# Last FFN projection moved from split float32r operands to plain float32, with its remainder blocks, weight group and semaphore counts removed

A Trainium2 kernel in raw Bass, reviewed for correctness before it was run.

## The reference

~~~python
import numpy as np
import jax
import jax.numpy as jnp
def _softmax(x, axis=-1):
    return jax.nn.softmax(x, axis=axis)
def _gelu(x):
    return jax.nn.gelu(x, approximate=True)
def _silu(x):
    return jax.nn.silu(x)
def _sigmoid(x):
    return jax.nn.sigmoid(x)
def _layernorm(x, axis=-1, eps=1e-05):
    m = jnp.mean(x, axis=axis, keepdims=True)
    v = jnp.var(x, axis=axis, keepdims=True)
    return (x - m) / jnp.sqrt(v + eps)
def _scatter_add(tgt, idx, src, axis=0):
    return tgt.at[idx].add(src)
def _segment_sum(src, seg, n):
    return jax.ops.segment_sum(src, seg, n)
kernel_name = 'mk_seq_postln_d1_jaxref_r8_b71119'
def setup_inputs(seed: int=0):
    np.random.seed(seed)
    _w = jnp.asarray
    def _L0_attn_setup():
        import jax, jax.numpy as jnp
        import numpy as np
        HID = 128
        NH = 16
        HD = HID // NH
        RANK = 16
        B, L = (2, 256)
        key = jax.random.key(seed)
        ks = jax.random.split(key, 9)
        s = 0.02
        return {'x': jax.random.normal(ks[0], (B, L, HID), dtype=jnp.float32), 'Wq': jax.random.normal(ks[1], (HID, HID), dtype=jnp.float32) * s, 'Wk': jax.random.normal(ks[2], (HID, HID), dtype=jnp.float32) * s, 'Wv': jax.random.normal(ks[3], (HID, HID), dtype=jnp.float32) * s, 'Wg': jax.random.normal(ks[4], (HID, HID), dtype=jnp.float32) * s, 'Wgk1': jax.random.normal(ks[5], (HID, RANK), dtype=jnp.float32) * s, 'Wgk2': jax.random.normal(ks[6], (RANK, HID), dtype=jnp.float32) * s, 'bgk2': jnp.zeros((HID,), dtype=jnp.float32), 'gamma': jnp.ones((HID,), dtype=jnp.float32), 'beta': jnp.zeros((HID,), dtype=jnp.float32), 'Wout': jax.random.normal(ks[7], (HID, HID), dtype=jnp.float32) * s}
    _L0_attn_in = _L0_attn_setup()
    def _L0_ffn_setup():
        import jax, jax.numpy as jnp
        import numpy as np
        D_IN, D_HID = (128, 512)
        def _ternary(key, shape):
            return jax.random.randint(key, shape, -1, 2).astype(jnp.float32)
        def _tlin(x, w, s):
            return jnp.einsum('bsi,oi->bso', x, w) * s
        key = jax.random.key(seed)
        ks = jax.random.split(key, 12)
        inv = lambda fan: 1.0 / np.sqrt(fan).astype(np.float32)
        return {'x': jax.random.normal(ks[0], (4, 256, D_IN), dtype=jnp.float32), 'w1_w': _ternary(ks[1], (D_HID, D_IN)), 'w1_s': jax.random.uniform(ks[2], (D_HID,), dtype=jnp.float32) * inv(D_IN), 'w2_w': _ternary(ks[3], (D_HID, D_IN)), 'w2_s': jax.random.uniform(ks[4], (D_HID,), dtype=jnp.float32) * inv(D_IN), 'h1_w': _ternary(ks[5], (D_HID, D_HID)), 'h1_s': jax.random.uniform(ks[6], (D_HID,), dtype=jnp.float32) * inv(D_HID), 'h2_w': _ternary(ks[7], (D_HID, D_HID)), 'h2_s': jax.random.uniform(ks[8], (D_HID,), dtype=jnp.float32) * inv(D_HID), 'w3_w': _ternary(ks[9], (D_IN, D_HID)), 'w3_s': jax.random.uniform(ks[10], (D_IN,), dtype=jnp.float32) * inv(D_HID)}
    _L0_ffn_in = _L0_ffn_setup()
    _d = {'L0_attn_x': _L0_attn_in['x'], 'L0_attn_Wq': _L0_attn_in['Wq'], 'L0_attn_Wk': _L0_attn_in['Wk'], 'L0_attn_Wv': _L0_attn_in['Wv'], 'L0_attn_Wg': _L0_attn_in['Wg'], 'L0_attn_Wgk1': _L0_attn_in['Wgk1'], 'L0_attn_Wgk2': _L0_attn_in['Wgk2'], 'L0_attn_bgk2': _L0_attn_in['bgk2'], 'L0_attn_gamma': _L0_attn_in['gamma'], 'L0_attn_beta': _L0_attn_in['beta'], 'L0_attn_Wout': _L0_attn_in['Wout'], 'L0_ffn_w1_w': _L0_ffn_in['w1_w'], 'L0_ffn_w1_s': _L0_ffn_in['w1_s'], 'L0_ffn_w2_w': _L0_ffn_in['w2_w'], 'L0_ffn_w2_s': _L0_ffn_in['w2_s'], 'L0_ffn_h1_w': _L0_ffn_in['h1_w'], 'L0_ffn_h1_s': _L0_ffn_in['h1_s'], 'L0_ffn_h2_w': _L0_ffn_in['h2_w'], 'L0_ffn_h2_s': _L0_ffn_in['h2_s'], 'L0_ffn_w3_w': _L0_ffn_in['w3_w'], 'L0_ffn_w3_s': _L0_ffn_in['w3_s']}
    _x0 = _d['L0_attn_x']
    _d['L0_attn_x'] = jax.random.normal(jax.random.fold_in(jax.random.key(seed), 1), (4, 512, 128), dtype=_x0.dtype)
    del _x0
    return _d
def reference(L0_attn_x, L0_attn_Wq, L0_attn_Wk, L0_attn_Wv, L0_attn_Wg, L0_attn_Wgk1, L0_attn_Wgk2, L0_attn_bgk2, L0_attn_gamma, L0_attn_beta, L0_attn_Wout, L0_ffn_w1_w, L0_ffn_w1_s, L0_ffn_w2_w, L0_ffn_w2_s, L0_ffn_h1_w, L0_ffn_h1_s, L0_ffn_h2_w, L0_ffn_h2_s, L0_ffn_w3_w, L0_ffn_w3_s):
    def _L0_attn_ref(x, Wq, Wk, Wv, Wg, Wgk1, Wgk2, bgk2, gamma, beta, Wout):
        import jax, jax.numpy as jnp
        import numpy as np
        HID = 128
        NH = 16
        HD = HID // NH
        RANK = 16
        B, L = (2, 256)
        Bb, Ll, Hid = x.shape
        H, Dh = (NH, HD)
        q = (x @ Wq).reshape(Bb, Ll, H, Dh)
        k = (x @ Wk).reshape(Bb, Ll, H, Dh)
        v = (x @ Wv).reshape(Bb, Ll, H, Dh)
        gk = (jax.nn.log_sigmoid(x @ Wgk1 @ Wgk2 + bgk2) / 16.0).reshape(Bb, Ll, H, Dh)
        qT = jnp.transpose(q, (1, 0, 2, 3))
        kT = jnp.transpose(k, (1, 0, 2, 3))
        vT = jnp.transpose(v, (1, 0, 2, 3))
        gT = jnp.transpose(gk, (1, 0, 2, 3))
        def step(state, inp):
            qt, kt, vt, gt = inp
            gate = jnp.exp(gt)
            state = state * gate[..., None] + vt[..., None] * kt[..., None, :]
            out_t = jnp.einsum('bhvk,bhk->bhv', state, qt)
            return (state, out_t)
        state0 = jnp.zeros((Bb, H, Dh, Dh), dtype=x.dtype)
        _, outs = jax.lax.scan(step, state0, (qT, kT, vT, gT))
        out = jnp.transpose(outs, (1, 0, 2, 3)).reshape(Bb, Ll, Hid)
        mu = out.mean(-1, keepdims=True)
        var = out.var(-1, keepdims=True)
        out = (out - mu) / jnp.sqrt(var + 1e-05) * gamma + beta
        out = out * jax.nn.silu(x @ Wg)
        return out @ Wout
    def _L0_ffn_ref(x, w1_w, w1_s, w2_w, w2_s, h1_w, h1_s, h2_w, h2_s, w3_w, w3_s):
        import jax, jax.numpy as jnp
        import numpy as np
        D_IN, D_HID = (128, 512)
        def _ternary(key, shape):
            return jax.random.randint(key, shape, -1, 2).astype(jnp.float32)
        def _tlin(x, w, s):
            return jnp.einsum('bsi,oi->bso', x, w) * s
        h = jax.nn.silu(_tlin(x, w1_w, w1_s)) * _tlin(x, w2_w, w2_s)
        h = jax.nn.gelu(_tlin(h, h1_w, h1_s), approximate=False)
        h = jax.nn.gelu(_tlin(h, h2_w, h2_s), approximate=False)
        return _tlin(h, w3_w, w3_s)
    x = L0_attn_x
    x = _layernorm(x + _L0_attn_ref(x, L0_attn_Wq, L0_attn_Wk, L0_attn_Wv, L0_attn_Wg, L0_attn_Wgk1, L0_attn_Wgk2, L0_attn_bgk2, L0_attn_gamma, L0_attn_beta, L0_attn_Wout), axis=-1)
    x = _layernorm(x + _L0_ffn_ref(x, L0_ffn_w1_w, L0_ffn_w1_s, L0_ffn_w2_w, L0_ffn_w2_s, L0_ffn_h1_w, L0_ffn_h1_s, L0_ffn_h2_w, L0_ffn_h2_s, L0_ffn_w3_w, L0_ffn_w3_s), axis=-1)
    return x
_drawn_inputs = setup_inputs
def setup_inputs(seed=0):
    import zlib
    import numpy as np
    out = dict(_drawn_inputs(seed))
    spreads = {'L0_attn_bgk2': (0.0, 2.0), 'L0_attn_gamma': (1.0, 0.6), 'L0_attn_beta': (0.0, 2.0)}
    factors = {'L0_attn_Wgk1': 64.0,
     'L0_attn_Wgk2': 64.0,
     'L0_ffn_w1_w': 8.0,
     'L0_ffn_w1_s': 8.0,
     'L0_ffn_w2_w': 8.0,
     'L0_ffn_w2_s': 8.0,
     'L0_ffn_h1_w': 8.0,
     'L0_ffn_h1_s': 8.0,
     'L0_ffn_h2_w': 8.0,
     'L0_ffn_h2_s': 8.0,
     'L0_ffn_w3_w': 8.0,
     'L0_ffn_w3_s': 8.0}
    for name, (base, spread) in spreads.items():
        noise = np.random.default_rng([zlib.crc32(name.encode()), seed]).standard_normal(out[name].shape)
        drawn = base * np.exp(spread * noise) if base else spread * noise
        out[name] = jnp.asarray(drawn.astype(out[name].dtype))
    for name, factor in factors.items():
        out[name] = (out[name] * factor).astype(out[name].dtype)
    return out
~~~

## The kernel before

This version passed the check below.

Parts that the change does not touch are left out, as marked.

~~~python
from contextlib import ExitStack
import concourse.bass as bass
from concourse import mybir
P = 128
F32 = mybir.dt.float32
F32R = mybir.dt.float32r
ALU = mybir.AluOpType
ACT = mybir.ActivationFunctionType
EPS = 1e-5
GATE_SCALE = 1.0 / 16.0
SILU_SET, GELU_SET = "silu_and_others", "gelu_and_others"
def gla_ffn_kernel(nc, x, xT0, proj, gk1T, gk2, bias, cols, Wout, w12T, hT, w3T, out):
    B, L, HID = x.shape
    RANK = gk1T.shape[0]
    D_HID = w12T.shape[2]
    HEADS = 16
    DH = HID // HEADS
    TILES = L // P
    OB = D_HID // P
    assert HID == P and L == 512 and DH == 8 and OB == 4
    with ExitStack() as ctx:
        def sb(name, shape, dt=F32):
            return ctx.enter_context(nc.sbuf_tensor(name, shape, dt))
        def sem(name):
            return ctx.enter_context(nc.semaphore(name))
        def arena(name, nbytes, *tensors):
            base = -(-nc.sbuf_base // 32) * 32
            slab = sb(name, [P, nbytes // 4])
            return [nc.alloc_sbuf_tensor_at(n, shape, dt, offset=base + off) for n, shape, dt, off in tensors]
        ROW = L * 4
        x_hi, x_lo, f1_hi, f1_lo = arena(
            "place_f1", 2 * B * ROW, ("x_hi", [P, B, L], F32R, 0), ("x_lo", [P, B, L], F32R, B * ROW),
            ("f1_hi", [P, OB, L], F32R, 0), ("f1_lo", [P, OB, L], F32R, OB * ROW))
        h_raw, f2_hi, f2_lo = arena(
            "place_f2", 2 * OB * ROW, ("h_raw", [P, 2, OB, D_HID], F32, 0),
            ("f2_hi", [P, OB, L], F32R, 0), ("f2_lo", [P, OB, L], F32R, OB * ROW))
        w12_raw, w3_raw, out_tok = arena(
            "place_out", B * ROW, ("w12_raw", [P, 2, D_HID], F32, 0), ("w3_raw", [P, OB, HID], F32, 2 * ROW),
            ("out_tok", [P, B, TILES, HID], F32, 0))
        rep_f, xT0_raw, y = arena(
            "place_y", 4 * ROW, ("rep_f", [P, DH, P], F32, 0), ("xT0_raw", [P, L], F32, 3 * ROW), ("y", [P, 4, L], F32, 0))
        x_tok = sb("x_tok", [P, B, TILES, HID])
        proj_raw = sb("proj_raw", [P, 4, HID])
        proj_hi = sb("proj_hi", [P, 5, HID], F32R)
        proj_lo = sb("proj_lo", [P, 5, HID], F32R)
        wgk1T = sb("wgk1T", [RANK, HID])
        bias_row = sb("bias_row", [1, HID])
# ... lines 48 to 51 left out
        wout_beta = sb("wout_beta", [P, HID])
        VECS = 4 * OB + 3
        vec_cols = sb("vec_cols", [P, VECS])
        scales = vec_cols[:, 0:4 * OB].rearrange("p (n o) -> p n o", o=OB)
        w3_col, gamma_col, beta_col = (vec_cols[:, 4 * OB + n:4 * OB + n + 1] for n in range(3))
        w12_hi = sb("w12_hi", [P, 2, D_HID], F32R)
        w12_lo = sb("w12_lo", [P, 2, D_HID], F32R)
        h_hi = sb("h_hi", [P, 2, OB, D_HID], F32R)
        h_lo = sb("h_lo", [P, 2, OB, D_HID], F32R)
        w3_hi = sb("w3_hi", [P, OB, HID], F32R)
        w3_lo = sb("w3_lo", [P, OB, HID], F32R)
        ident = sb("ident", [P, P])
        center = sb("center", [P, P])
        rep = sb("rep", [P, DH, P], F32R)
        lo_sums = sb("lo_sums", [P, 6])
        lo_any = sb("lo_any", [P, 6])
        lo_flag = sb("lo_flag", [1, 1], mybir.dt.int32)
        ones = sb("ones", [P, 1])
        half_neg = sb("half_neg", [P, TILES])
        eps = sb("eps", [P, TILES])
        kv_tok = sb("kv_tok", [P, B, TILES, 2 * HID])
        q_hi = sb("q_hi", [P, B, L], F32R)
        q_lo = sb("q_lo", [P, B, L], F32R)
        silu_g = sb("silu_g", [P, B, L])
        z_a, x2_hi, x2_lo = arena(
# ... lines 77 to 91 left out
        SLOTS = 3
# ... lines 93 to 100 left out
        A = [ctx.enter_context(nc.psum_tensor(f"att{i}", [P, L], F32)) for i in range(4)]
        F = [ctx.enter_context(nc.psum_tensor(f"ffn{i}", [P, L], F32)) for i in range(4)]
# ... lines 103 to 116 left out
        consts_ready = sem("consts_ready")
        rep_ready = sem("rep_ready")
        ones_row_ready = sem("ones_row_ready")
        proj_hi_ready = sem("proj_hi_ready")
        proj_lo_ready = sem("proj_lo_ready")
        gk12_ready = sem("gk12_ready")
        w12_hi_loaded = sem("w12_hi_loaded")
        h1_hi_loaded = sem("h1_hi_loaded")
        h2_hi_loaded = sem("h2_hi_loaded")
        w3_hi_loaded = sem("w3_hi_loaded")
        wT_lo_ready = sem("wT_lo_ready")
        lo_summed = sem("lo_summed")
        lo_any_ready = sem("lo_any_ready")
        lo_count_ready = sem("lo_count_ready")
        lo_flag_ready = sem("lo_flag_ready")
        wout_beta_ready = sem("wout_beta_ready")
        beta_part_ready = sem("beta_part_ready")
        beta_part_added = sem("beta_part_added")
        xT_ready = sem("xT_ready")
# ... lines 136 to 201 left out
        def tile(j):
            return slice(j * P, (j + 1) * P)
        def flat(t):
            return t.rearrange("p a d -> p (a d)")
        weight_groups = [(flat(w12_raw[:]), flat(w12_hi[:]), flat(w12_lo[:]), (w12_loaded, w12_hi_loaded))]
        for n in range(OB):
            pair = slice(2 * (n % 2), 2 * (n % 2) + 2)
            weight_groups.append((flat(h_raw[:, n // 2, pair]), flat(h_hi[:, n // 2, pair]),
                                  flat(h_lo[:, n // 2, pair]), ((h1_loaded, h1_hi_loaded), (h2_loaded, h2_hi_loaded))[n // 2]))
        weight_groups.append((flat(w3_raw[:]), flat(w3_hi[:]), flat(w3_lo[:]), (w3_loaded, w3_hi_loaded)))
        WG = len(weight_groups)
        ALL_BLOCKS = [(layer, o) for layer in range(3) for o in range(OB)]
        ON_POOL = [(0, 0), (0, 1), (0, 2), (1, 0), (1, 1)]
        ON_DVE = [n for n in ALL_BLOCKS if n not in ON_POOL]
        hidden = ((f1_hi, f1_lo), (f2_hi, f2_lo), (f1_hi, f1_lo))
        def rested(b, layer, o):
            side, order = (pool_rested, ON_POOL) if (layer, o) in ON_POOL else (dve_rested, ON_DVE)
            return side, len(order) * b + order.index((layer, o)) + 1
        def out_bank(layer, o):
            return F[((2 * o + 1) % 4, o, (o + 2) % 4)[layer]]
        def full_block(layer, o):
            if (layer, o) not in ON_POOL:
                return out_bank(layer, o)[:]
            return full[:, o % SLOTS]
# ... lines 226 to 229 left out
        HALVES = (slice(0, L // 2), slice(L // 2, L))
        LAST_W3 = (F[2], F[3])
        LAST_Y = (A[0], A[1])
        X_BANK = (None, F[0], F[1], F[2])
        Z_BANK = (A[3], F[3], F[0], F[1])
        KV_BANKS = ((A[1], A[2]), (F[3], F[2]), (F[3], F[2]), (F[3], F[2]))
        Q_BANK = (A[0], F[0], F[0], F[0])
        G_BANK = (F[1], F[2], F[3], F[0])
        U_ON_DVE, LATER_U_ON_DVE = (2, 3), 1
        block = ctx.enter_context(nc.Block())
        @block.sync
        def _(sp):
            sp.dma_start(xT0_raw[:], xT0).then_inc(xT0_loaded, 16)
            sp.dma_start(proj_raw[:, 0:2], proj[:, 0:2]).then_inc(kv_w_loaded, 16)
            sp.dma_start(wgk1T[:], gk1T).then_inc(gk_loaded, 16)
            sp.dma_start(wgk2[:], gk2).then_inc(gk_loaded, 16)
            sp.dma_start(bias_row[:], bias).then_inc(gk_loaded, 16)
            sp.dma_start(proj_raw[:, 2:4], proj[:, 2:4]).then_inc(qg_w_loaded, 16)
            sp.dma_start(x_tok[:, 1], x_rows[1]).then_inc(x_loaded[1], 16)
            sp.dma_start(w12_raw[:], w12T).then_inc(w12_loaded, 16)
            for b in range(2, B):
                sp.dma_start(x_tok[:, b], x_rows[b]).then_inc(x_loaded[b], 16)
            sp.dma_start(h_raw[:, 0], hT[:, 0]).then_inc(h1_loaded, 16)
            sp.dma_start(vec_cols[:], cols).then_inc(vecs_loaded, 16)
            sp.dma_start(wout[:], Wout).then_inc(wout_loaded, 16)
            sp.dma_start(h_raw[:, 1], hT[:, 1]).then_inc(h2_loaded, 16)
            sp.dma_start(w3_raw[:], w3T).then_inc(w3_loaded, 16)
            sp.dma_start(x_tok[:, 0], x_rows[0]).then_inc(x_loaded[0], 16)
            def store_out(b):
                sp.wait_ge(out_ready, TILES * (b + 1) + 1)
                sp.dma_start(out_rows[b], out_tok[:, b]).then_inc(out_stored, 16)
            with sp.Fori(0, B - 1) as b:
                store_out(b)
            for h in range(2):
                pair = slice(2 * h, 2 * h + 2)
                sp.wait_ge(out_ready, TILES * (B - 1) + 2 * (h + 1) + 1)
                sp.dma_start(out_rows[B - 1][:, pair], out_tok[:, B - 1, pair]).then_inc(out_stored, 16)
            sp.wait_ge(out_stored, 16 * (B + 1))
        @block.gpsimd
        def _(pool):
            nc.gpsimd.memset(ident[:], 0.0).then_inc(consts_zero, 1)
            nc.gpsimd.memset(rep_f[:], 0.0).then_inc(consts_zero, 1)
            nc.gpsimd.memset(center[:], -1.0 / P).then_inc(consts_zero, 1)
            pool.wait_ge(consts_zero, 1)
            nc.gpsimd.affine_select(out=ident[:], in_=ident[:], compare_op=ALU.not_equal, fill=1.0, base=0,
                                    pattern=[[-1, P]], channel_multiplier=1).then_inc(consts_ready, 1)
            nc.gpsimd.memset(ones_row[:].bitcast(F32), 1.0).then_inc(ones_row_ready, 1)
            pool.wait_ge(consts_zero, 2)
            rep_v = rep_f[:].rearrange("p k (h v) -> p k h v", v=DH)
            nc.gpsimd.affine_select(out=rep_v, in_=rep_v, compare_op=ALU.not_equal, fill=1.0, base=0,
# ... lines 280 to 283 left out
            nc.gpsimd.memset(ones[:], 1.0).then_inc(consts_ready, 1)
            pool.wait_ge(consts_zero, 3)
            nc.gpsimd.affine_select(out=center[:], in_=center[:], compare_op=ALU.not_equal, fill=1.0 - 1.0 / P, base=0,
                                    pattern=[[-1, P]], channel_multiplier=1).then_inc(consts_ready, 1)
            pool.wait_ge(consts_ready, 6)
            def outer_products(b, tiles):
                for j in tiles:
# ... lines 291 to 300 left out
            def sum_over_k(b, ks):
                for k in ks:
                    pool.wait_ge(y_ready, DH * b + k + 1)
                    if k == 1:
                        if not (isinstance(b, int) and b == 0):
                            pool.wait_ge(oT_ready, b)
                        first = y[:, 0]
                    else:
                        pool.wait_ge(summed, (DH - 3) * b + k - 1)
                        first = o_acc[:]
                    nc.gpsimd.tensor_tensor(o_acc[:], first, y[:, k % 4], ALU.add).then_inc(summed, 1)
            def rstd_of(b, var, var_ready, rstd, rstd_ready):
                pool.wait_ge(var_ready, b + 1)
                nc.gpsimd.tensor_tensor(rstd[:], var[:], half_neg[:], ALU.pow).then_inc(rstd_ready, 1)
            def o_rstd_of(b):
# ... lines 316 to 318 left out
            def e_rstd_of(b):
                rstd_of(b, e_var, e_var_ready, e_rstd, e_rstd_ready)
                pool.wait_ge(e_rstd_ready, b + 1)
                pool.wait_ge(e_minus_ready, b + 1)
                pool.wait_ge(out_ready, TILES * b + 1)
                nc.gpsimd.tensor_tensor(e_shift[:], e_minus[:], e_rstd[:], ALU.mult).then_inc(e_shift_ready, 1)
            def rest(b, layer, o):
                if layer == 0:
                    pool.wait_ge(f1_hi_ready, OB * b + o + 1)
                    pool.wait_ge(f1_ready, OB * b + o + 1)
                else:
                    pool.wait_ge(gelu_ready, 2 * OB * b + OB * (layer - 1) + o + 1)
                hi, lo = hidden[layer]
                nc.gpsimd.tensor_tensor(lo[:, o], full_block(layer, o), hi[:, o].bitcast(F32),
                                        ALU.subtract).then_inc(pool_rested, 1)
            def weight_lo(n):
                raw, hi, lo, (raw_loaded, hi_loaded) = weight_groups[n]
                pool.wait_ge(raw_loaded, 16)
                pool.wait_ge(hi_loaded, 16)
                nc.gpsimd.tensor_tensor(lo, raw, hi.bitcast(F32), ALU.subtract).then_inc(wT_lo_ready, 1)
            def first_layer(b, follows):
# ... lines 340 to 353 left out
            def ffn_middle(b, f, follows):
                if follows:
                    sum_over_k(b + 1, range(3, DH - 2))
                rest(b, 1, 0)
                rest(b, 1, 1)
                if f is not None:
                    e_rstd_of(f)
            pool.dma_start(w12_hi[:], w12T).then_inc(w12_hi_loaded, 16)
            pool.dma_start(h_hi[:, 0], hT[:, 0]).then_inc(h1_hi_loaded, 16)
            pool.dma_start(h_hi[:, 1], hT[:, 1]).then_inc(h2_hi_loaded, 16)
            pool.dma_start(w3_hi[:], w3T).then_inc(w3_hi_loaded, 16)
            outer_products(0, [j for j in range(TILES) if j not in U_ON_DVE])
            weight_lo(0)
            weight_lo(1)
            sum_over_k(0, (1,))
            weight_lo(2)
            sum_over_k(0, (2,))
            weight_lo(3)
            sum_over_k(0, (3,))
            weight_lo(4)
            sum_over_k(0, (4, 5))
            weight_lo(5)
            attention_end(0, (1, 2), True)
            first_layer(0, True)
            ffn_middle(0, None, True)
            with pool.Fori(0, B - 2) as i:
                attention_end(i + 1, (2,), True)
                first_layer(i + 1, True)
                ffn_middle(i + 1, i, True)
            attention_end(B - 1, (), False)
            first_layer(B - 1, False)
            ffn_middle(B - 1, B - 2, False)
            for h in range(2):
                pair = slice(2 * h, 2 * h + 2)
                pool.wait_ge(e_var_ready, B + h)
                nc.gpsimd.tensor_tensor(e_rstd[:, pair], e_var[:, pair], half_neg[:, pair],
                                        ALU.pow).then_inc(e_rstd_ready, 1)
                pool.wait_ge(e_rstd_ready, B + h)
                pool.wait_ge(e_minus_ready, B + h)
                pool.wait_ge(out_ready, TILES * (B - 1) + 1)
                nc.gpsimd.tensor_tensor(e_shift[:, pair], e_minus[:, pair], e_rstd[:, pair],
                                        ALU.mult).then_inc(e_shift_ready, 1)
        @block.tensor
        def _(pe):
# ... lines 398 to 403 left out
            def transpose_x(b):
                pe.wait_ge(x_loaded[b], 16)
                for j in range(TILES):
                    last = nc.tensor.transpose(X_BANK[b][:, tile(j)], x_tok[:, b, j, :], ident[:])
                last.then_inc(xT_ready, 1)
            def project_kv(b):
                if b == 0:
# ... lines 411 to 466 left out
            def transpose_u(b, k):
# ... lines 468 to 478 left out
                for j in range(TILES):
                    last = nc.tensor.transpose(A[2 + k % 2][:, tile(j)], u_tok[:, j, k], ident[:])
                last.then_inc(uT_ready, 1)
            def transpose_o(b):
                pe.wait_ge(o_ready, b + 1)
                for j in range(TILES):
                    last = nc.tensor.transpose(A[2][:, tile(j)], o_acc[:, tile(j)], ident[:])
                last.then_inc(oT_ready, 1)
            def center_o(b):
                pe.wait_ge(o_ready, b + 1)
                nc.tensor.matmul(A[3][:], center[:], o_acc[:], start=True, stop=True).then_inc(centered, 1)
            def project_beta(b):
                pe.wait_ge(silu_g_ready, b + 1)
                pe.wait_ge(wout_beta_ready, 1)
                for j in range(TILES):
                    last = nc.tensor.matmul(G_BANK[b][:, tile(j)], silu_g[:, b, tile(j)], wout_beta[:],
                                            start=True, stop=True)
                last.then_inc(beta_part_ready, 1)
            def project_out(b):
                pe.wait_ge(gated, b + 1)
                for j in range(TILES):
                    last = nc.tensor.matmul(A[0][:, tile(j)], og[:, tile(j)], wout[:], start=True, stop=True)
                last.then_inc(r_ready, 1)
            def transpose_x2(b):
                for j in range(TILES):
                    pe.wait_ge(x2_ready, TILES * b + j + 1)
                    last = nc.tensor.transpose(A[1][:, tile(j)], x2[:, j], ident[:])
                last.then_inc(x2T_ready, 1)
            def bank_read(b, layer, o):
                if layer == 0:
                    pe.wait_ge(f1_ready, OB * b + o + 1)
                else:
                    pe.wait_ge(gelu_ready, 2 * OB * b + OB * (layer - 1) + o + 1)
                if (layer, o) not in ON_POOL:
                    pe.wait_ge(*rested(b, layer, o))
            def ffn_in(b, o, with_lo):
                if o == 0:
                    pe.wait_ge(x2_hi_ready, b + 1)
                    if isinstance(b, int) and b == 0:
                        pe.wait_ge(beta_part_added, B)
                if o == 1:
                    pe.wait_ge(yT_ready, b + 1)
                if o >= 2:
                    pe.wait_ge(silu_a_ready, OB * b + o - 1)
                for n, ready in ((0, a_ready), (1, b_ready)):
# ... lines 524 to 531 left out
                    nc.tensor.matmul(bank[:], w12_hi[:, n, tile(o)], x2_lo[:], start=False,
                                     stop=True).then_inc(ready, 1)
            def ffn_hidden(b, layer, o, with_lo):
                src_hi = hidden[layer - 1][0]
                bank = out_bank(layer, o)
# ... lines 537 to 542 left out
                for c in range(OB):
                    if layer == 1:
                        pe.wait_ge(f1_hi_ready, OB * b + c + 1)
                    else:
                        pe.wait_ge(gelu_hi_ready, 2 * OB * b + c + 1)
                    nc.tensor.matmul(bank[:], h_hi[:, layer - 1, c, tile(o)], src_hi[:, c],
                                     start=(c == 0), stop=False)
                    if with_lo:
                        nc.tensor.matmul(bank[:], h_lo[:, layer - 1, c, tile(o)], src_hi[:, c],
                                         start=False, stop=False)
            def ffn_hidden_rest(b, layer, o):
                for c in range(OB):
                    pe.wait_ge(*rested(b, layer - 1, c))
                    last = nc.tensor.matmul(out_bank(layer, o)[:], h_hi[:, layer - 1, c, tile(o)],
                                            hidden[layer - 1][1][:, c], start=False, stop=(c == OB - 1))
                last.then_inc(hid_ready, 1)
            def ffn_out_hi(b, with_lo):
                bank_read(b, 2, 0)
                for c in range(OB):
                    pe.wait_ge(gelu_hi_ready, 2 * OB * b + OB + c + 1)
                    nc.tensor.matmul(W3_BANK[:], w3_hi[:, c], f1_hi[:, c], start=(c == 0), stop=False)
                    if with_lo:
                        nc.tensor.matmul(W3_BANK[:], w3_lo[:, c], f1_hi[:, c], start=False, stop=False)
            def ffn_out_rest(b):
                for c in range(OB):
                    pe.wait_ge(*rested(b, 2, c))
                    last = nc.tensor.matmul(W3_BANK[:], w3_hi[:, c], f1_lo[:, c], start=False, stop=(c == OB - 1))
                last.then_inc(w3_ready, 1)
            def last_out(with_lo):
                b = B - 1
                for h, half in enumerate(HALVES):
                    bank_read(b, 2, h)
                    for c in range(OB):
                        pe.wait_ge(gelu_hi_ready, 2 * OB * b + OB + c + 1)
                        nc.tensor.matmul(LAST_W3[h][:, half], w3_hi[:, c], f1_hi[:, c, half], start=(c == 0), stop=False)
                        if with_lo:
                            nc.tensor.matmul(LAST_W3[h][:, half], w3_lo[:, c], f1_hi[:, c, half], start=False, stop=False)
                    for c in range(OB):
                        pe.wait_ge(*rested(b, 2, c))
                        last = nc.tensor.matmul(LAST_W3[h][:, half], w3_hi[:, c], f1_lo[:, c, half], start=False,
                                                stop=(c == OB - 1))
                    last.then_inc(w3_ready, 1)
                for h in range(2):
                    pe.wait_ge(yT_ready, b + 2 + h)
                    for j in (2 * h, 2 * h + 1):
                        last = nc.tensor.transpose(LAST_Y[h][:, tile(j)], yT[:, tile(j)], ident[:])
                    last.then_inc(y_tok_ready, 1)
            def transpose_y(b):
                pe.wait_ge(yT_ready, b + 2)
                for j in range(TILES):
                    last = nc.tensor.transpose(Y_BANK[:, tile(j)], yT[:, tile(j)], ident[:])
                last.then_inc(y_tok_ready, 1)
            def count_lo():
                pe.wait_ge(lo_any_ready, 1)
                pe.wait_ge(y_ready, DH)
                for n in range(WG):
                    last = nc.tensor.matmul(A[1][0:1, 0:1], lo_any[:, n:n + 1], ones[:], start=(n == 0),
                                            stop=(n == WG - 1))
                last.then_inc(lo_count_ready, 1)
            def first_layer(b, f, with_lo, follows):
                if follows:
                    transpose_u(b + 1, 0)
# ... lines 605 to 618 left out
            def step(a, f, with_lo, follows):
# ... lines 620 to 638 left out
                ffn_hidden(f, 2, 0, with_lo)
                project_out(a)
                ffn_hidden_rest(f, 2, 0)
                ffn_hidden(f, 2, 1, with_lo)
                ffn_hidden_rest(f, 2, 1)
                ffn_hidden(f, 2, 2, with_lo)
                ffn_hidden_rest(f, 2, 2)
                ffn_hidden(f, 2, 3, with_lo)
                ffn_hidden_rest(f, 2, 3)
                ffn_out_hi(f, with_lo)
                transpose_x2(a)
                ffn_out_rest(f)
                first_layer(a, f, with_lo, follows)
            def rows(with_lo):
                transpose_x2(0)
                first_layer(0, None, with_lo, True)
                with pe.Fori(0, B - 2) as i:
                    step(i + 1, i, with_lo, True)
                step(B - 1, B - 2, with_lo, False)
                for layer in (1, 2):
                    for o in range(OB):
                        ffn_hidden(B - 1, layer, o, with_lo)
                        ffn_hidden_rest(B - 1, layer, o)
                last_out(with_lo)
            pe.wait_ge(gk_loaded, 48)
            nc.tensor.matmul(A[3][:, P:2 * P], wgk1T[:], wgk2[:], start=True, stop=True).then_inc(gk12_ready, 1)
            project_kv(0)
            project_z(0)
            project_q(0)
            pe.wait_ge(consts_ready, 1)
            transpose_x(1)
            transpose_u(0, 0)
            transpose_u(0, 1)
# ... lines 672 to 699 left out
            project_g(2)
            project_out(0)
            project_g(3)
            project_beta(1)
            project_beta(2)
            project_beta(3)
            count_lo()
            pe.wait_ge(lo_flag_ready, 1)
            exact = pe.value_load(lo_flag[0:1, 0:1], min_val=0, max_val=1)
            with pe.If(exact):
                rows(False)
            with pe.Else():
                rows(True)
        @block.scalar
        def _(act):
            def round_x(b):
                if b == 0:
                    act.wait_ge(xT0_loaded, 16)
                    nc.scalar.copy(x_hi[:, 0], xT0_raw[:]).then_inc(x_hi_ready, 1)
                else:
                    act.wait_ge(xT_ready, b)
                    nc.scalar.copy(x_hi[:, b], X_BANK[b][:]).then_inc(x_hi_ready, 1)
            def copy_kv(b):
                for pair in range(2):
# ... lines 724 to 729 left out
            def log_part(b):
# ... lines 731 to 735 left out
                act.wait_ge(z_abs_ready, b + 1)
                nc.scalar.activation(z, z, ACT.Exp, scale=-1.0).then_inc(z_exp_ready, 1)
                act.wait_ge(z_exp_ready, b + 1)
                nc.scalar.activation(z, z, ACT.Ln, bias=1.0).then_inc(z_ln_ready, 1)
# ... lines 740 to 745 left out
            def fold_beta():
                act.wait_ge(wout_loaded, 16)
                act.wait_ge(vecs_loaded, 16)
                nc.scalar.activation(wout_beta[:], wout[:], ACT.Identity, scale=beta_col).then_inc(wout_beta_ready, 1)
            def keep_x2(b):
                act.wait_ge(x2_ready, TILES * (b + 1))
# ... lines 752 to 757 left out
            def ffn_silu(b, o):
                act.wait_ge(a_ready, OB * b + o + 1)
                if o >= SLOTS:
                    act.wait_ge(f1_ready, OB * b + o - SLOTS + 1)
                    if (0, o - SLOTS) in ON_POOL:
                        act.wait_ge(*rested(b, 0, o - SLOTS))
                nc.scalar.activation(full[:, o % SLOTS], F[(2 * o) % 4][:], ACT.Silu,
                                     scale=scales[:, 0, o:o + 1]).then_inc(silu_a_ready, 1)
            def ffn_round(b, o):
                act.wait_ge(f1_ready, OB * b + o + 1)
                nc.scalar.copy(f1_hi[:, o], full_block(0, o)).then_inc(f1_hi_ready, 1)
            def ffn_gelu(b, layer, o):
                n = 2 * OB * b + OB * (layer - 1) + o + 1
                if layer == 2 and o == 0:
                    act.wait_ge(hid_ready, 2 * OB * b + OB)
                act.wait_ge(hid_ready, n)
                bank = out_bank(layer, o)
                nc.scalar.activation(hidden[layer][0][:, o], bank[:], ACT.Gelu,
                                     scale=scales[:, 1 + layer, o:o + 1]).then_inc(gelu_hi_ready, 1)
                act.wait_ge(gelu_hi_ready, n)
                nc.scalar.activation(full_block(layer, o), bank[:], ACT.Gelu,
                                     scale=scales[:, 1 + layer, o:o + 1]).then_inc(gelu_ready, 1)
            def scale_y(b):
                act.wait_ge(w3_ready, b + 1)
                nc.scalar.activation(yT[:], W3_BANK[:], ACT.Identity, scale=w3_col).then_inc(yT_ready, 1)
            def out_normalise(b):
                act.wait_ge(e_rstd_ready, b + 1)
                act.wait_ge(e_shift_ready, b + 1)
                for j in range(TILES):
                    nc.scalar.activation(out_tok[:, b, j], out_tok[:, b, j], ACT.Identity, scale=e_rstd[:, j:j + 1],
                                         bias=e_shift[:, j:j + 1]).then_inc(out_ready, 1)
            def sum_lo(n):
                scratch = full[:, 0:2].rearrange("p n t -> p (n t)")
                _, _, lo, _ = weight_groups[n]
# ... lines 792 to 794 left out
                nc.scalar.activation(scratch[:, 0:lo.shape[1]], lo.bitcast(F32), ACT.Abs,
                                     accum_out=lo_sums[:, n:n + 1]).then_inc(lo_summed, 1)
            def first_layer(b, f, out_too):
                for o in range(OB):
# ... lines 799 to 849 left out
            nc.scalar.preload_act_table_set(SILU_SET)
            silu_of_g(0)
            fold_beta()
            sum_lo(2)
            sum_lo(3)
            round_q(3)
            sum_lo(4)
            silu_of_g(1)
            silu_of_g(2)
            sum_lo(5)
            silu_of_g(3)
            round_x2(0)
            for o in range(OB):
                ffn_silu(0, o)
                if o >= 1:
                    ffn_round(0, o - 1)
            ffn_round(0, OB - 1)
            nc.scalar.preload_act_table_set(GELU_SET)
            keep_x2(0)
# ... lines 869 to 877 left out
            for h, half in enumerate(HALVES):
                act.wait_ge(w3_ready, B + h)
                nc.scalar.activation(yT[:, half], LAST_W3[h][:, half], ACT.Identity, scale=w3_col).then_inc(yT_ready, 1)
            for h in range(2):
                act.wait_ge(e_rstd_ready, B + h)
                act.wait_ge(e_shift_ready, B + h)
                for j in (2 * h, 2 * h + 1):
                    nc.scalar.activation(out_tok[:, last_row, j], out_tok[:, last_row, j], ACT.Identity,
                                         scale=e_rstd[:, j:j + 1], bias=e_shift[:, j:j + 1]).then_inc(out_ready, 1)
        @block.vector
        def _(dve):
# ... lines 889 to 991 left out
                dve.wait_ge(silu_a_ready, OB * b + o + 1)
                nc.vector.scalar_tensor_tensor(full_block(0, o), bank[:], scales[:, 1, o:o + 1], full[:, o % SLOTS],
                                               ALU.mult, ALU.mult).then_inc(f1_ready, 1)
            def rest(b, layer, o):
                if (layer, o) in ON_POOL:
                    return
                if layer == 0:
                    dve.wait_ge(f1_hi_ready, OB * b + o + 1)
                else:
                    dve.wait_ge(gelu_ready, 2 * OB * b + OB * (layer - 1) + o + 1)
                hi, lo = hidden[layer]
                nc.vector.tensor_tensor(lo[:, o], full_block(layer, o), hi[:, o].bitcast(F32),
                                        ALU.subtract).then_inc(dve_rested, 1)
            def add_x2(b):
                dve.wait_ge(y_tok_ready, b + 1)
                dve.wait_ge(x2_kept, b + 1)
                nc.vector.tensor_tensor(out_tok[:, b].rearrange("p j c -> p (j c)"), Y_BANK[:],
                                        x_tok[:, b].rearrange("p j c -> p (j c)"), ALU.add).then_inc(e_sum_ready, 1)
            def e_statistics(b):
# ... lines 1011 to 1053 left out
                rest(f, 1, 2)
            def make_x2(a, f, follows):
                apply_gate(a)
                o_token_stats(a)
                rest(f, 1, 3)
                o_mean_and_variance(a)
                if follows:
                    outer_product(a + 1, LATER_U_ON_DVE)
                add_x(a)
                rest(f, 2, 0)
                rest(f, 2, 1)
                x2_normalise(a)
                rest(f, 2, 2)
                rest(f, 2, 3)
                rest_of_x2(a)
            dve.sem_inc(out_ready, 1)
            dve.sem_inc(e_sum_ready, 1)
            dve.sem_inc(yT_ready, 1)
            rest_of_x(0)
            dve.wait_ge(proj_hi_ready, 1)
            nc.vector.tensor_tensor(proj_lo[:, 0:2], proj_raw[:, 0:2], proj_hi[:, 0:2].bitcast(F32),
                                    ALU.subtract).then_inc(proj_lo_ready, 1)
            dve.wait_ge(proj_hi_ready, 2)
# ... lines 1077 to 1119 left out
            dve.wait_ge(lo_summed, WG)
            nc.vector.tensor_scalar(lo_any[:], lo_sums[:], 0.0, 1.0, ALU.not_equal, ALU.mult).then_inc(lo_any_ready, 1)
            x2_normalise(0)
            flag_lo()
# ... lines 1124 to 1135 left out
                scan(i + 2, 1)
                read_out(i + 2, 0)
                first_layer(i + 1, i, True)
                attention_end(i + 2, i + 1, i)
            make_x2(B - 1, B - 2, False)
            first_layer(B - 1, B - 2, False)
            e_statistics(B - 2)
            e_mean_and_variance(B - 2)
            last_row = B - 1
            for layer in (1, 2):
                for o in range(OB):
                    rest(last_row, layer, o)
            for h in range(2):
                pair = slice(2 * h, 2 * h + 2)
                dve.wait_ge(y_tok_ready, B + h)
                dve.wait_ge(x2_kept, B)
                nc.vector.tensor_tensor(out_tok[:, last_row, pair].rearrange("p j c -> p (j c)"),
                                        LAST_Y[h][:, HALVES[h]], x_tok[:, last_row, pair].rearrange("p j c -> p (j c)"),
                                        ALU.add).then_inc(e_sum_ready, 1)
                dve.wait_ge(e_sum_ready, B + 1 + h)
                for j in (2 * h, 2 * h + 1):
                    nc.vector.bn_stats(e_stats[:, j], out_tok[:, last_row, j]).then_inc(e_stats_ready, 1)
                dve.wait_ge(e_stats_ready, TILES * last_row + 2 * (h + 1))
                for j in (2 * h, 2 * h + 1):
                    nc.vector.bn_aggr(e_mv[:, j], e_stats[:, j]).then_inc(e_mv_ready, 1)
                dve.wait_ge(e_mv_ready, TILES * last_row + 2 * (h + 1))
                nc.vector.tensor_tensor(e_var[:, pair], e_mv[:, pair, 1], eps[:, pair], ALU.add).then_inc(e_var_ready, 1)
                nc.vector.tensor_scalar(e_minus[:, pair], e_mv[:, pair, 0], -1.0, 1.0, ALU.mult,
                                        ALU.mult).then_inc(e_minus_ready, 1)
def laid_out(inputs):
    import numpy as np
    get = {k.split("_", 1)[1]: np.asarray(v) for k, v in inputs.items()}
    D_HID, HID = get["ffn_w1_w"].shape
    OB = D_HID // HID
# ... lines 1170 to 1182 left out
def kernel(**inputs):
# ... lines 1184 to 1187 left out
    args = [nc.dram_tensor(n, a.shape, mybir.dt.from_np(a.dtype), kind="ExternalInput").ap()
            for n, a in arrays.items()]
    out = nc.dram_tensor("out_0", inputs['L0_attn_x'].shape, F32, kind="ExternalOutput").ap()
# ... lines 1191 to 1194 left out
~~~

## The change

The third FFN projection stops splitting its operands into rounded and remainder parts. The second hidden layer's Gelu is written once, in full float32, to `f3`, and the output matmul multiplies it by an unsplit float32 `w3`. That removes four remainder subtractions and four second Gelu passes per row, the sixth weight group with its `w3_hi` load and zero test, and, in the exact arm, half of the output matmul calls. The semaphore `gelu_ready` now counts first-hidden-layer blocks only, and `ON_DVE` drops its layer-2 entries.

~~~diff
--- before.py
+++ after.py
@@ -27,16 +27,16 @@
             base = -(-nc.sbuf_base // 32) * 32
             slab = sb(name, [P, nbytes // 4])
             return [nc.alloc_sbuf_tensor_at(n, shape, dt, offset=base + off) for n, shape, dt, off in tensors]
         ROW = L * 4
-        x_hi, x_lo, f1_hi, f1_lo = arena(
+        x_hi, x_lo, f1_hi, f1_lo, f3 = arena(
             "place_f1", 2 * B * ROW, ("x_hi", [P, B, L], F32R, 0), ("x_lo", [P, B, L], F32R, B * ROW),
-            ("f1_hi", [P, OB, L], F32R, 0), ("f1_lo", [P, OB, L], F32R, OB * ROW))
+            ("f1_hi", [P, OB, L], F32R, 0), ("f1_lo", [P, OB, L], F32R, OB * ROW), ("f3", [P, OB, L], F32, 0))
         h_raw, f2_hi, f2_lo = arena(
             "place_f2", 2 * OB * ROW, ("h_raw", [P, 2, OB, D_HID], F32, 0),
             ("f2_hi", [P, OB, L], F32R, 0), ("f2_lo", [P, OB, L], F32R, OB * ROW))
-        w12_raw, w3_raw, out_tok = arena(
-            "place_out", B * ROW, ("w12_raw", [P, 2, D_HID], F32, 0), ("w3_raw", [P, OB, HID], F32, 2 * ROW),
+        w12_raw, out_tok = arena(
+            "place_out", B * ROW, ("w12_raw", [P, 2, D_HID], F32, 0),
             ("out_tok", [P, B, TILES, HID], F32, 0))
         rep_f, xT0_raw, y = arena(
             "place_y", 4 * ROW, ("rep_f", [P, DH, P], F32, 0), ("xT0_raw", [P, L], F32, 3 * ROW), ("y", [P, 4, L], F32, 0))
         x_tok = sb("x_tok", [P, B, TILES, HID])
@@ -57,15 +57,14 @@
         w12_hi = sb("w12_hi", [P, 2, D_HID], F32R)
         w12_lo = sb("w12_lo", [P, 2, D_HID], F32R)
         h_hi = sb("h_hi", [P, 2, OB, D_HID], F32R)
         h_lo = sb("h_lo", [P, 2, OB, D_HID], F32R)
-        w3_hi = sb("w3_hi", [P, OB, HID], F32R)
-        w3_lo = sb("w3_lo", [P, OB, HID], F32R)
+        w3 = sb("w3", [P, OB, HID])
         ident = sb("ident", [P, P])
         center = sb("center", [P, P])
         rep = sb("rep", [P, DH, P], F32R)
-        lo_sums = sb("lo_sums", [P, 6])
-        lo_any = sb("lo_any", [P, 6])
+        lo_sums = sb("lo_sums", [P, 5])
+        lo_any = sb("lo_any", [P, 5])
         lo_flag = sb("lo_flag", [1, 1], mybir.dt.int32)
         ones = sb("ones", [P, 1])
         half_neg = sb("half_neg", [P, TILES])
         eps = sb("eps", [P, TILES])
@@ -122,9 +121,8 @@
         gk12_ready = sem("gk12_ready")
         w12_hi_loaded = sem("w12_hi_loaded")
         h1_hi_loaded = sem("h1_hi_loaded")
         h2_hi_loaded = sem("h2_hi_loaded")
-        w3_hi_loaded = sem("w3_hi_loaded")
         wT_lo_ready = sem("wT_lo_ready")
         lo_summed = sem("lo_summed")
         lo_any_ready = sem("lo_any_ready")
         lo_count_ready = sem("lo_count_ready")
@@ -207,14 +205,13 @@
         for n in range(OB):
             pair = slice(2 * (n % 2), 2 * (n % 2) + 2)
             weight_groups.append((flat(h_raw[:, n // 2, pair]), flat(h_hi[:, n // 2, pair]),
                                   flat(h_lo[:, n // 2, pair]), ((h1_loaded, h1_hi_loaded), (h2_loaded, h2_hi_loaded))[n // 2]))
-        weight_groups.append((flat(w3_raw[:]), flat(w3_hi[:]), flat(w3_lo[:]), (w3_loaded, w3_hi_loaded)))
         WG = len(weight_groups)
-        ALL_BLOCKS = [(layer, o) for layer in range(3) for o in range(OB)]
+        ALL_BLOCKS = [(layer, o) for layer in range(2) for o in range(OB)]
         ON_POOL = [(0, 0), (0, 1), (0, 2), (1, 0), (1, 1)]
         ON_DVE = [n for n in ALL_BLOCKS if n not in ON_POOL]
-        hidden = ((f1_hi, f1_lo), (f2_hi, f2_lo), (f1_hi, f1_lo))
+        hidden = ((f1_hi, f1_lo), (f2_hi, f2_lo))
         def rested(b, layer, o):
             side, order = (pool_rested, ON_POOL) if (layer, o) in ON_POOL else (dve_rested, ON_DVE)
             return side, len(order) * b + order.index((layer, o)) + 1
         def out_bank(layer, o):
@@ -252,9 +249,9 @@
             sp.dma_start(h_raw[:, 0], hT[:, 0]).then_inc(h1_loaded, 16)
             sp.dma_start(vec_cols[:], cols).then_inc(vecs_loaded, 16)
             sp.dma_start(wout[:], Wout).then_inc(wout_loaded, 16)
             sp.dma_start(h_raw[:, 1], hT[:, 1]).then_inc(h2_loaded, 16)
-            sp.dma_start(w3_raw[:], w3T).then_inc(w3_loaded, 16)
+            sp.dma_start(w3[:], w3T).then_inc(w3_loaded, 16)
             sp.dma_start(x_tok[:, 0], x_rows[0]).then_inc(x_loaded[0], 16)
             def store_out(b):
                 sp.wait_ge(out_ready, TILES * (b + 1) + 1)
                 sp.dma_start(out_rows[b], out_tok[:, b]).then_inc(out_stored, 16)
@@ -326,9 +323,9 @@
                 if layer == 0:
                     pool.wait_ge(f1_hi_ready, OB * b + o + 1)
                     pool.wait_ge(f1_ready, OB * b + o + 1)
                 else:
-                    pool.wait_ge(gelu_ready, 2 * OB * b + OB * (layer - 1) + o + 1)
+                    pool.wait_ge(gelu_ready, OB * b + o + 1)
                 hi, lo = hidden[layer]
                 nc.gpsimd.tensor_tensor(lo[:, o], full_block(layer, o), hi[:, o].bitcast(F32),
                                         ALU.subtract).then_inc(pool_rested, 1)
             def weight_lo(n):
@@ -360,9 +357,8 @@
                     e_rstd_of(f)
             pool.dma_start(w12_hi[:], w12T).then_inc(w12_hi_loaded, 16)
             pool.dma_start(h_hi[:, 0], hT[:, 0]).then_inc(h1_hi_loaded, 16)
             pool.dma_start(h_hi[:, 1], hT[:, 1]).then_inc(h2_hi_loaded, 16)
-            pool.dma_start(w3_hi[:], w3T).then_inc(w3_hi_loaded, 16)
             outer_products(0, [j for j in range(TILES) if j not in U_ON_DVE])
             weight_lo(0)
             weight_lo(1)
             sum_over_k(0, (1,))
@@ -371,9 +367,8 @@
             weight_lo(3)
             sum_over_k(0, (3,))
             weight_lo(4)
             sum_over_k(0, (4, 5))
-            weight_lo(5)
             attention_end(0, (1, 2), True)
             first_layer(0, True)
             ffn_middle(0, None, True)
             with pool.Fori(0, B - 2) as i:
@@ -506,10 +501,13 @@
                 last.then_inc(x2T_ready, 1)
             def bank_read(b, layer, o):
                 if layer == 0:
                     pe.wait_ge(f1_ready, OB * b + o + 1)
+                elif layer == 2:
+                    pe.wait_ge(gelu_hi_ready, 2 * OB * b + OB + o + 1)
+                    return
                 else:
-                    pe.wait_ge(gelu_ready, 2 * OB * b + OB * (layer - 1) + o + 1)
+                    pe.wait_ge(gelu_ready, OB * b + o + 1)
                 if (layer, o) not in ON_POOL:
                     pe.wait_ge(*rested(b, layer, o))
             def ffn_in(b, o, with_lo):
                 if o == 0:
@@ -555,32 +553,20 @@
                     pe.wait_ge(*rested(b, layer - 1, c))
                     last = nc.tensor.matmul(out_bank(layer, o)[:], h_hi[:, layer - 1, c, tile(o)],
                                             hidden[layer - 1][1][:, c], start=False, stop=(c == OB - 1))
                 last.then_inc(hid_ready, 1)
-            def ffn_out_hi(b, with_lo):
-                bank_read(b, 2, 0)
+            def ffn_out(b):
                 for c in range(OB):
                     pe.wait_ge(gelu_hi_ready, 2 * OB * b + OB + c + 1)
-                    nc.tensor.matmul(W3_BANK[:], w3_hi[:, c], f1_hi[:, c], start=(c == 0), stop=False)
-                    if with_lo:
-                        nc.tensor.matmul(W3_BANK[:], w3_lo[:, c], f1_hi[:, c], start=False, stop=False)
-            def ffn_out_rest(b):
-                for c in range(OB):
-                    pe.wait_ge(*rested(b, 2, c))
-                    last = nc.tensor.matmul(W3_BANK[:], w3_hi[:, c], f1_lo[:, c], start=False, stop=(c == OB - 1))
+                    last = nc.tensor.matmul(W3_BANK[:], w3[:, c], f3[:, c], start=(c == 0), stop=(c == OB - 1))
                 last.then_inc(w3_ready, 1)
-            def last_out(with_lo):
+            def last_out():
                 b = B - 1
                 for h, half in enumerate(HALVES):
                     bank_read(b, 2, h)
                     for c in range(OB):
                         pe.wait_ge(gelu_hi_ready, 2 * OB * b + OB + c + 1)
-                        nc.tensor.matmul(LAST_W3[h][:, half], w3_hi[:, c], f1_hi[:, c, half], start=(c == 0), stop=False)
-                        if with_lo:
-                            nc.tensor.matmul(LAST_W3[h][:, half], w3_lo[:, c], f1_hi[:, c, half], start=False, stop=False)
-                    for c in range(OB):
-                        pe.wait_ge(*rested(b, 2, c))
-                        last = nc.tensor.matmul(LAST_W3[h][:, half], w3_hi[:, c], f1_lo[:, c, half], start=False,
+                        last = nc.tensor.matmul(LAST_W3[h][:, half], w3[:, c], f3[:, c, half], start=(c == 0),
                                                 stop=(c == OB - 1))
                     last.then_inc(w3_ready, 1)
                 for h in range(2):
                     pe.wait_ge(yT_ready, b + 2 + h)
@@ -644,11 +630,10 @@
                 ffn_hidden(f, 2, 2, with_lo)
                 ffn_hidden_rest(f, 2, 2)
                 ffn_hidden(f, 2, 3, with_lo)
                 ffn_hidden_rest(f, 2, 3)
-                ffn_out_hi(f, with_lo)
+                ffn_out(f)
                 transpose_x2(a)
-                ffn_out_rest(f)
                 first_layer(a, f, with_lo, follows)
             def rows(with_lo):
                 transpose_x2(0)
                 first_layer(0, None, with_lo, True)
@@ -658,9 +643,9 @@
                 for layer in (1, 2):
                     for o in range(OB):
                         ffn_hidden(B - 1, layer, o, with_lo)
                         ffn_hidden_rest(B - 1, layer, o)
-                last_out(with_lo)
+                last_out()
             pe.wait_ge(gk_loaded, 48)
             nc.tensor.matmul(A[3][:, P:2 * P], wgk1T[:], wgk2[:], start=True, stop=True).then_inc(gk12_ready, 1)
             project_kv(0)
             project_z(0)
@@ -705,8 +690,9 @@
             project_beta(3)
             count_lo()
             pe.wait_ge(lo_flag_ready, 1)
             exact = pe.value_load(lo_flag[0:1, 0:1], min_val=0, max_val=1)
+            pe.wait_ge(w3_loaded, 16)
             with pe.If(exact):
                 rows(False)
             with pe.Else():
                 rows(True)
@@ -771,10 +757,12 @@
                 if layer == 2 and o == 0:
                     act.wait_ge(hid_ready, 2 * OB * b + OB)
                 act.wait_ge(hid_ready, n)
                 bank = out_bank(layer, o)
-                nc.scalar.activation(hidden[layer][0][:, o], bank[:], ACT.Gelu,
-                                     scale=scales[:, 1 + layer, o:o + 1]).then_inc(gelu_hi_ready, 1)
+                dst = f3[:, o] if layer == 2 else f2_hi[:, o]
+                nc.scalar.activation(dst, bank[:], ACT.Gelu, scale=scales[:, 1 + layer, o:o + 1]).then_inc(gelu_hi_ready, 1)
+                if layer == 2:
+                    return
                 act.wait_ge(gelu_hi_ready, n)
                 nc.scalar.activation(full_block(layer, o), bank[:], ACT.Gelu,
                                      scale=scales[:, 1 + layer, o:o + 1]).then_inc(gelu_ready, 1)
             def scale_y(b):
@@ -855,9 +843,8 @@
             round_q(3)
             sum_lo(4)
             silu_of_g(1)
             silu_of_g(2)
-            sum_lo(5)
             silu_of_g(3)
             round_x2(0)
             for o in range(OB):
                 ffn_silu(0, o)
@@ -997,9 +984,9 @@
                     return
                 if layer == 0:
                     dve.wait_ge(f1_hi_ready, OB * b + o + 1)
                 else:
-                    dve.wait_ge(gelu_ready, 2 * OB * b + OB * (layer - 1) + o + 1)
+                    dve.wait_ge(gelu_ready, OB * b + o + 1)
                 hi, lo = hidden[layer]
                 nc.vector.tensor_tensor(lo[:, o], full_block(layer, o), hi[:, o].bitcast(F32),
                                         ALU.subtract).then_inc(dve_rested, 1)
             def add_x2(b):
@@ -1059,13 +1046,9 @@
                 o_mean_and_variance(a)
                 if follows:
                     outer_product(a + 1, LATER_U_ON_DVE)
                 add_x(a)
-                rest(f, 2, 0)
-                rest(f, 2, 1)
                 x2_normalise(a)
-                rest(f, 2, 2)
-                rest(f, 2, 3)
                 rest_of_x2(a)
             dve.sem_inc(out_ready, 1)
             dve.sem_inc(e_sum_ready, 1)
             dve.sem_inc(yT_ready, 1)
@@ -1141,11 +1124,10 @@
             first_layer(B - 1, B - 2, False)
             e_statistics(B - 2)
             e_mean_and_variance(B - 2)
             last_row = B - 1
-            for layer in (1, 2):
-                for o in range(OB):
-                    rest(last_row, layer, o)
+            for o in range(OB):
+                rest(last_row, 1, o)
             for h in range(2):
                 pair = slice(2 * h, 2 * h + 2)
                 dve.wait_ge(y_tok_ready, B + h)
                 dve.wait_ge(x2_kept, B)
~~~

## The check

The check is the build for the chip, then a run in the instruction-level simulator with its race detector on. The run must end, and the outputs must be finite and agree with the reference within bounds. The ways it can end:

A. it passes
B. a data race: two accesses to the same memory (SBUF, PSUM or DRAM) that nothing orders, a PSUM bank conflict among them
C. a semaphore race: a wait that different increments can meet, or an increment or clear that is not ordered with a wait and can change what the wait sees
D. deadlock or hang: instructions wait on each other for ever, whether the build finds the cycle, the simulator stops, or the run times out
E. NaN or inf turns up in an output or on the way
F. wrong values: finite, but they differ from the reference by more than the check allows
G. a read of memory that was never written or still holds another tile's data, or an access out of bounds
H. the build refuses the kernel: no space, an operand or instruction that the hardware rules do not allow, or a check of the builder such as low-precision accumulation
I. the chip stops the program with an error

## The review, before the run

**f3 over f1_hi.** `f3` sits at offset 0 of `place_f1`: 4·512·4 = 8192 bytes, exactly where `f1_hi` lies.
- Write: ACT writes `f3[:, o]` only after `hid_ready >= 2*OB*b + OB + o + 1`. All four layer-1 matmul groups have then finished with `f1_hi`. They had waited on `rested(b, 0, c)`, so the Pool and DVE reads of `f1_hi` are done too.
- Reuse: `ffn_round(a, o)` waits on `f1_ready`. That follows `b_ready` from `ffn_in(a, o)`, which PE issues after `ffn_out(f)`. The old kernel protected `f1_hi` by the same chain.

**f1_lo and f2.** `f1_lo` now has only layer-0 writers, and its readers end with layer 1. The next row's `f2_hi` write follows ACT's wait for all eight `hid_ready` counts of the previous row.

**Counts.**
- `gelu_ready` rises 4 per row. The waits in Pool `rest`, DVE `rest` and `bank_read` all became `OB*b + o + 1`.
- `gelu_hi_ready` still rises 8 per row. Layer-2 waits use `2*OB*b + OB + c + 1`, which matches.
- `ON_DVE` is now (0,3), (1,2), (1,3), so targets are 3b+1, 3b+2 and 3b+3. DVE issues them in that order, and the last row does (1,2) and (1,3) from `rest(last_row, 1, o)`.
- `ON_POOL` keeps five entries.
- `WG` is 5. `lo_sums` and `lo_any` have five columns, and `weight_lo(5)` and `sum_lo(5)` are both gone. The `lo_summed` wait and `count_lo` follow `WG`.

**PSUM.** Layer-2 blocks use F2, F3, F0, F1 and are now read once, by ACT.
- `ffn_out` no longer calls `bank_read(b, 2, 0)`, but its c=0 wait is the same condition.
- It waits for all four blocks before `ffn_in(a, 0)` takes F0 and F1.
- `last_out` uses F2 and F3 behind `bank_read(b, 2, h)`, which now returns before the layer-2 `rested` lookup.
- `start=(c == 0)` and `stop=(c == OB - 1)` form one group per bank, of at most 512 fp32 columns.

**w3.** It has its own buffer and one DMA. `pe.wait_ge(w3_loaded, 16)` stands before the branch, so both arms are covered. The old alias with `out_tok` row 2 is gone.

**Lost ordering: least trust.** The removed `rest(f, 2, *)` calls also told DVE how far ACT and PE had got, and told PE and ACT how far DVE had got.
- DVE: the only work affected is `x2_normalise(a)`. `rest_of_x2(a)` needs the transposed x2, which PE issues after `ffn_out(f)`.
- Readers of the old `x2` are `transpose_x2(f)` and `keep_x2(f)`. `rest(f, 1, 3)` still precedes the overwrite and waits for ACT's layer-1 Gelu. The peeled row runs `keep_x2(0)` before its Gelus, and the loop should repeat that order.
- PE: `transpose_x2(a)` waits on `x2_ready` directly after `ffn_out`, so it regains DVE's position.
- ACT: `scale_y(f)` can run earlier. The reader of `yT` is `transpose_y(f-1)`, before `ffn_out(f)` in PE order. An alias of `yT` with a DVE input inside the omitted allocations is the residual risk.

**Deadlock.** The old `ffn_out_hi` waited on the same four `gelu_hi_ready` values before `transpose_x2(a)`. The move adds no edge, and the other edits mostly delete waits.

**Build.** SBUF use falls. A float32 matmul with 512 columns already exists in `center_o`, and float32 accumulation over several calls exists in `count_lo`. Both operands are F32.

**Numerics.** A float32 product replaces hi·hi + hi·lo, so precision should not drop. `scale_y` still applies `w3_col`.

Chances: A 89%, B 4%, C 1%, D 2%, E 0.5%, F 1.5%, G 0.5%, H 1%, I 0.5%.

Forecast: A

## The result

The version passed the check. It also gave the right result on a Trainium2 chip.

## Why

The version passed the check and gave the right result on a chip. No run with a part left out is shown, so every slip named below is reasoned from the code and not run.

**`f3` on the bytes of `f1_hi`.** Both start at offset 0 of `place_f1` and take 4·512·4 = 8192 bytes per partition.
- ACT writes `f3[:, o]` after `act.wait_ge(hid_ready, n)`, with n = 2·OB·b + OB + o + 1. That count lies past the four layer-1 groups, which are the PE readers of `f1_hi`.
- The other readers, Pool and DVE in `rest(b, 0, o)`, are covered as well. `ffn_hidden_rest` waits on `rested(b, layer - 1, c)` for all four blocks before it raises `hid_ready`.
- In the other direction, PE runs `ffn_out(f)` before `first_layer(a, f, with_lo, follows)`. `ffn_round` overwrites the bytes only after `f1_ready` of the new row.
- Placing `f3` at `f2_hi` instead would have put ACT's output over the operand that the later layer-2 groups still read.

**`gelu_ready`.** It now rises four times a row, since `ffn_gelu` returns early for layer 2.
- The waits in Pool `rest`, DVE `rest` and `bank_read` are all `OB * b + o + 1`.
- Had the wait in Pool `rest` kept the old form, the first block of row 1 would wait for 9, while only 8 increments exist by the end of that row. Layer 2 would then stall on `rested`.

**`dve_rested`.** `ALL_BLOCKS` with `range(2)` leaves three entries in `ON_DVE`: (0,3), (1,2) and (1,3).
- The targets are 3b+1, 3b+2 and 3b+3, and DVE makes three increments a row.
- With `range(3)` left in place, `rested(1, 0, 3)` would be 8, while the fourth increment is the one meant.

**The weight test.** `WG` is 5, and group 5 is gone from both `weight_lo` and `sum_lo`. `dve.wait_ge(lo_summed, WG)` and the loop in `count_lo` follow `WG`. Dropping only `sum_lo(5)` would have left DVE waiting for a sixth increment.

**`w3`.** No engine now prepares it, so the DMA is its only writer and PE its only reader. `pe.wait_ge(w3_loaded, 16)` before `pe.If(exact)` covers both arms. Without it, nothing in the printed code orders the load before the matmul.

**PSUM.** Each layer-2 bank now has one reader, ACT's single Gelu pass.
- The first matmul of `ffn_out` waits at c = 0, through `gelu_hi_ready`, for ACT's pass over block (2, 0), the block that `bank_read(b, 2, 0)` named. Removing that call therefore loses nothing that ACT needs, and the DVE read that it also guarded no longer exists.
- In `last_out` the banks are F2 and F3. These are `out_bank(2, 0)` and `out_bank(2, 1)`, released by the new `elif layer == 2` branch.
- When the next row reaches `ffn_in` with o == 1, `pe.wait_ge(yT_ready, b + 1)` has waited for `scale_y` of the row before, because `yT_ready` starts at 1. That wait is unchanged.

**Deadlock.** In `step`, the old `ffn_out_hi` already waited for the four `gelu_hi_ready` values ahead of `transpose_x2(a)`. Moving the rest of the output matmul there adds no new wait.

**Open points.** Of the DVE rests that were removed, `rest(f, 2, 0)` and `rest(f, 2, 1)` also held `x2_normalise(a)` back. What orders it against older readers of `x2` lies partly in lines left out; the race detector found nothing. How close the plain float32 product comes to the bounds is also not shown, only that it lies inside them.

## On a chip

The check counts a PSUM bank conflict among the data races; on the chip, the Trainium skill's "PSUM — Partial Sum Buffer" says, one raises an error and can give wrong data. A simulator pass leaves open how the chip rounds the plain float32 matmul, on which nothing is shown. Here the one reported chip run gave the right result; it does not show the margin.

## The review in hindsight

The forecast was right. The deciding steps were "exactly where `f1_hi` lies" together with the `hid_ready` order, and the counts: "`gelu_ready` rises 4 per row" against `OB*b + o + 1`, and "targets are 3b+1, 3b+2 and 3b+3" against three DVE increments per row. It also asked what the deleted `rest(f, 2, *)` calls had ordered besides their own data, which is the right question for a change that removes waits.

Three points were looser than they read. "A float32 product replaces hi·hi + hi·lo, so precision should not drop" was given without support; the passing result shows only that the bounds hold. The chain "That follows `b_ready` from `ffn_in(a, o)`" was stated as seen, although the DVE wait on `b_ready` is not in the printed lines. The release of `W3_BANK` to the next row was not traced, although `pe.wait_ge(yT_ready, b + 1)` and the seed `dve.sem_inc(yT_ready, 1)` show the wait on `scale_y`. None of these changed the outcome.

## What to carry to other kernels

When a change removes a producer from a counted semaphore, recompute increments per trip and check every wait on it, lists whose length enters a target included; here `gelu_ready`, `dve_rested` and `lo_summed` all moved together. When the step that prepared a loaded buffer goes away, find the new first reader and check that something still orders the load before it, on every branch. Ask also what the deleted waits ordered besides their own data, and find the wait that still does so.
